# A change to a kernel

A Trainium2 kernel in raw Bass. Each change is traced through the code before it is run; then its result is given, and at the end why.

## The inputs

From the reference program:

~~~python
kernel_name = 'mk_decoder_preln_d1_seqx_r8_9f3df1'
~~~

The reference program's inputs, by name, type and shape:

~~~text
x: float32 [16, 64, 512]
ctx_4096: float32 [16, 64, 512]
L0_attn_Wq: float32 [4096, 512]
L0_attn_bq: float32 [4096]
L0_attn_Wk: float32 [1024, 512]
L0_attn_bk: float32 [1024]
L0_attn_Wv: float32 [1024, 512]
L0_attn_bv: float32 [1024]
L0_attn_Wo: float32 [512, 4096]
L0_attn_M: float32 [8, 128, 128]
L0_attn_z: float32 [8, 128]
L0_xattn_Wq: float32 [512, 4096]
L0_xattn_Wk: float32 [512, 512]
L0_xattn_Wv: float32 [512, 512]
L0_xattn_Wo: float32 [4096, 512]
L0_ffn_router_weight: float32 [64, 512]
L0_ffn_router_bias: float32 [64]
L0_ffn_expert_bias: float32 [64, 512]
~~~

## The kernel

This version passes the check below. Parts that the changes do not touch are left out, as marked.

~~~python
import concourse.bass as bass
from concourse import mybir
from contextlib import ExitStack
def decoder_layer(
    nc: bass.Bass,
    x_in: bass.AP,
    ctx_in: bass.AP,
    attn_Wq: bass.AP,
    attn_bq: bass.AP,
    attn_Wo: bass.AP,
    attn_M: bass.AP,
    attn_z: bass.AP,
# ... lines 13 to 20 left out
):
    F = mybir.dt.float32
    R = mybir.dt.float32r
# ... lines 24 to 26 left out
    P = 128
    B, S, D = x_in.shape
    NT = B * S // P
    KC = D // P
    NTOK = B * S
    HALF = NTOK // 2
    H = attn_Wq.shape[0] // P
    MH = attn_M.shape[0]
    GREP = H // MH
    KV = x_Wk.shape[1] // P
    GH = H // KV
    NE = router_w.shape[0]
    SCALE = float(P) ** -0.5
    LN_EPS = 1e-5
    DEN_EPS = 1e-6
    assert (NT, KC, H, MH, KV, GH, NE) == (8, 4, 32, 8, 4, 8, 64)
    x_tiles = x_in.rearrange("b s d -> (b s) d").rearrange("(t p) d -> p t d", p=P)
    ctx_tiles = ctx_in.rearrange("b s d -> (b s) d").rearrange("(t p) d -> p t d", p=P)
    out_tiles = out.rearrange("b s d -> (b s) d").rearrange("(t p) d -> p t d", p=P)
    wqa_heads = attn_Wq.rearrange("(m g p) k -> g p m k", g=GREP, p=P)[0]
    bq_heads = attn_bq.rearrange("(a m g p) -> g a m p", a=1, g=GREP, p=P)[0]
    woa_heads = attn_Wo.rearrange("(o p) (m c) -> m p o c", p=P, m=MH)
    mem_heads = attn_M.rearrange("m d e -> d m e")
    wk_rows = x_Wk.rearrange("(k p) n -> p k n", p=P)
    wv_rows = x_Wv.rearrange("(k p) n -> p k n", p=P)
    wq_rows = x_Wq.rearrange("(k p) n -> p k n", p=P)
    wo_rows = x_Wo.rearrange("(h p) n -> p h n", p=P)
    keys_dram = nc.dram_tensor("keys_dram", (KV, 2, P, NTOK), F, kind="Internal").ap()
    vals_dram = nc.dram_tensor("vals_dram", (2, NTOK, KV * P), F, kind="Internal").ap()
    ctx = ExitStack()
    with ctx:
        def sb(name, shape, dt=F, stack=ctx):
# ... lines 59 to 68 stand in the diff
        rden = sb("rden", [P, 2, 4])
        stats = sb("stats", [P, 6])
        meanvar = sb("meanvar", [P, 2])
        vareps = sb("vareps", [P, 1])
        rstd = sb("rstd", [P, 1])
        negmax = sb("negmax", [P, 2, 4])
        rowsum = sb("rowsum", [P, 2, 4])
# ... lines 76 to 82 stand in the diff
        wofold = sb("wofold", [P, 2, KC, P], F, first)
        wofT = sb("wofT", [P, 2, D], R, first)
        memT = sb("memT", [P, 2, P], R, first)
        mem = sb("mem", [P, MH // 2, P], F, first)
        xn = sb("xn", [P, 2, D], F, first)
        kvout = sb("kvout", [P, 2, D], F, first)
# ... lines 89 to 95 stand in the diff
        v_ring = sb("v_ring", [P, 2, 2, 2, P], R, second)
        probs = sb("probs", [P, 2, 4, P], F, second)
        pT = sb("pT", [P, 2, 2, 4 * P], R, second)
        second.close()
        bank = [ctx.enter_context(nc.psum_tensor(f"bank{i}", [P, 512], F)) for i in range(8)]
        ctxT = regA[:, :, :].rearrange("p a (k n) -> p a k n", k=KC)
        sigT = regA[:, :, :].rearrange("p a (m n) -> p a m n", m=MH)
        wq = regA[:, :, :].rearrange("p a (h k n) -> p a h k n", h=GH, k=KC)
        wkv1 = regB[:, :, :].rearrange("p a (w k n) -> p a w k n", w=2, k=KC)
        memwo = regB[:, :, :].rearrange("p a (m n) -> p a m n", m=MH)
        wqaT = regC[:, :, :].rearrange("p a (m k n) -> p a m k n", m=MH, k=KC)
        wkv2 = regC[:, :, :].rearrange("p a (w k n) -> p a w k n", w=2, k=KC)
        wo = regC[:, :, :].rearrange("p a (h n) -> p a h n", h=GH)
        ctx_raw = raw16[:, :].rearrange("p (t n) -> p t n", t=NT)
        woa_raw = raw16[:, :].rearrange("p (r o g n) -> p r o g n", r=2, o=KC, g=GREP)
        wo_raw = raw16[:, :].rearrange("p (h n) -> p h n", h=GH)
        wkv_raw = rawk[:, :].rearrange("p (w k n) -> p w k n", w=2, k=KC)
        wqa_raw = rawk[:, :].rearrange("p (m n) -> p m n", m=MH)
        bq_all = rawk[:, 0:MH * P].rearrange("p (m n) -> p m n", m=MH)
        z_all = rawk[:, MH * P:2 * MH * P].rearrange("p (m n) -> p m n", m=MH)
        kv_slots = (qneg[:, :], qb[:, :], kvout[:, 0, :], kvout[:, 1, :])
        e_xn = raw16[:, 0:2 * D].rearrange("p (r n) -> p r n", r=2)
        e_xnT = raw16[:, 2 * D:4 * D].rearrange("p (r k n) -> p r k n", r=2, k=KC)
        e_out = raw16[:, 4 * D:6 * D].rearrange("p (r n) -> p r n", r=2)
        def e_xn_of(e):
            return probs[:, 0, :, :].rearrange("p c n -> p (c n)") if e == NT - 1 else e_xn[:, e % 2, :]
        def e_out_of(e):
            return probs[:, 1, :, :].rearrange("p c n -> p (c n)") if e == NT - 1 else e_out[:, e % 2, :]
        rout_rows = raw16[0:NE, 5 * D:6 * D]
        expert = raw16[:, 6 * D:7 * D]
        routT = raw16[:, 7 * D:7 * D + KC * NE].rearrange("p (k n) -> p k n", k=KC)
        wq_flat = wq_raw[:, :, :].rearrange("p k n -> p (k n)")
        small = wq_flat[:, 0:10 * NE].rearrange("p (r w n) -> p r w n", r=2, w=5)
        e_both = regA[:, 0, 0:2 * D].rearrange("p (a n) -> p a n", a=2)
        e_wT = regA[:, 1, 0:2 * P].rearrange("p (r n) -> p r n", r=2)
        e_split = regA[:, 1, 2 * P:4 * P].rearrange("p (r n) -> p r n", r=2)
        rout_b = wq_flat[:, 14 * NE:15 * NE]
        top = wq_flat[:, 15 * NE:16 * NE].rearrange("p (r w n) -> p r w n", r=2, w=4)
        ctx_loaded = [sem(f"ctx_loaded{i}") for i in range(5)]
        wkv_loaded = [[sem(f"wv_loaded{i}") for i in range(2)], [sem(f"wk_loaded{i}") for i in range(2)]]
        x_loaded = [sem(f"x_loaded{i}") for i in range(4)]
        rows_loaded = sem("rows_loaded")
        mem_loaded = sem("mem_loaded")
        wqa_loaded = [sem(f"wqa_loaded{i}") for i in range(4)]
        woa_loaded = [sem(f"woa_loaded{i}") for i in range(2)]
        expert_loaded = sem("expert_loaded")
        consts_set = sem("consts_set")
        tr_done = sem("tr_done")
        tr_hi = sem("tr_hi")
# ... lines 145 to 180 left out
        q_saved = sem("q_saved")
# ... lines 182 to 184 left out
        exp_done = sem("exp_done")
        probs_ready = sem("probs_ready")
        pT_done = sem("pT_done")
        pT_hi = sem("pT_hi")
        pT_lo = sem("pT_lo")
        pv_done = sem("pv_done")
        oT_hi = sem("oT_hi")
        oT_lo = sem("oT_lo")
# ... lines 193 to 195 left out
        routT_ready = sem("routT_ready")
        e_xn_ready = sem("e_xn_ready")
        e_tr_done = sem("e_tr_done")
        e_xnT_ready = sem("e_xnT_ready")
        logits_done = sem("logits_done")
        logits_saved = sem("logits_saved")
# ... lines 202 to 208 left out
        e_wT_done = sem("e_wT_done")
        e_wT_ready = sem("e_wT_ready")
        mix_done = sem("mix_done")
        e_scaled = sem("e_scaled")
        e_out_ready = sem("e_out_ready")
# ... lines 214 to 220 left out
        def tr_mem(m):
            return TR_MEM + 2 * m
        def mm_query(i):
            return MM_MEM + (max(2 * i - 1, 0) if i <= MH else MH + i)
        def mm_memwo(m):
            return MM_MEM + 2 * m + 2
        def mm_act_count(k):
            in_memory = min(max((k - MM_MEM) // 2, 0), MH)
            return min(k + 1, MM_MEM) + in_memory + max(k + 1 - MM_VLAT, 0)
        def mm_dve_count(k):
            return min(max(k + 1 - MM_MEM, 0), MM_VLAT - MM_MEM)
        def tr_bank(k):
            return bank[k % 2]
        def mm_bank(k):
            if k in [mm_query(i) for i in range(0, MH, 2)]:
                return bank[7]
            return bank[2 + k % 2]
        def sig_bank(i):
# ... lines 239 to 246 stand in the diff
        TAKEN = -3.0e38
        block = ctx.enter_context(nc.Block())
        @block.sync
        def _(sp):
            def load_ctx(i):
                sp.dma_start(ctx_raw[:, 2 * i:2 * i + 2, :], ctx_tiles[:, 2 * i:2 * i + 2, :])\
                  .then_inc(ctx_loaded[i], 16)
            def load_wkv(w, halves=(0, 1)):
                for i in halves:
                    sp.dma_start(wkv_raw[:, w, 2 * i:2 * i + 2, :], (wv_rows, wk_rows)[w][:, 2 * i:2 * i + 2, :])\
                      .then_inc(wkv_loaded[w][i], 16)
            sp.dma_start(ctx_raw[:, 0, :], ctx_tiles[:, 0, :]).then_inc(ctx_loaded[0], 16)
            load_wkv(0, (0,))
            sp.dma_start(ctx_raw[:, 1, :], ctx_tiles[:, 1, :]).then_inc(ctx_loaded[4], 16)
            load_wkv(0, (1,))
            for i in range(1, 4):
                load_ctx(i)
            load_wkv(1)
            for i in range(4):
                sp.dma_start(resid[:, 2 * i:2 * i + 2, :], x_tiles[:, 2 * i:2 * i + 2, :])\
                  .then_inc(x_loaded[i], 16)
            sp.dma_start(mem[:, :, :], mem_heads[:, 0:MH // 2, :]).then_inc(mem_loaded, 16)
            for i in range(4):
                if i % 2 == 0:
                    sp.wait_ge(wkv_lo, 2 * i + KC)
# ... lines 272 to 288 left out
            sp.dma_start(wo_raw, wo_rows[:, 0:GH, :]).then_inc(wo_loaded, 16)
# ... lines 290 to 312 left out
            def step(g, t, last, first_step=False):
                n = 8 * g + t
                if not (last and t >= 5):
                    if not first_step:
# ... lines 317 to 323 left out
                if t == 1:
                    sp.wait_ge(wo_lo, 8 * g + 8)
                    sp.dma_start(wo_raw, wo_rows[:, bass.ds(8 * g + 8, GH), :]).then_inc(wo_loaded, 16)
                if 1 <= t <= 4:
                    j = t - 1
                    sp.wait_ge(wq_lo, 4 * g + 4 + j)
                    sp.dma_start(wq_raw[:, :, :],
                                 wq_rows[:, :, bass.ds((g + 1) * (GH * P) + 2 * j * P, 2 * P)])\
                      .then_inc(wq_loaded, 16)
            step(0, 0, False, True)
            with sp.Fori(0, KV - 1) as g:
# ... lines 335 to 337 left out
            def store(t):
                sp.wait_ge(e_out_ready, t + 1)
                sp.dma_start(out_tiles[:, t, :], e_out_of(t)).then_inc(out_written[t % 2], 16)
            for t in range(1, NT):
                step(KV - 1, t, True)
                if t >= 3:
                    store(t - 3)
                if t == 1:
                    sp.wait_ge(wo_lo, KV * GH)
                    sp.dma_start(rout_rows, router_w).then_inc(expert_loaded, 16)
                    sp.dma_start(rout_b, router_b.rearrange("(a n) -> a n", a=1).broadcast_to([P, NE]))\
                      .then_inc(expert_loaded, 16)
                    for part in range(2):
                        sp.dma_start(expert[part * NE:(part + 1) * NE, :], expert_b).then_inc(expert_loaded, 16)
# ... lines 352 to 356 left out
        def _(pool):
            nc.gpsimd.memset(neg_half[:, :], -0.5).then_inc(consts_set, 1)
            nc.gpsimd.memset(ident[:, :], 0.0).then_inc(consts_set, 1)
            pool.wait_ge(consts_set, 2)
            nc.gpsimd.affine_select(out=ident[:, :], in_=ident[:, :], compare_op=ALU.not_equal, fill=1.0,
# ... lines 362 to 368 left out
            for m in range(MH):
                pool.wait_ge(woa_loaded[m % 2], 16 * (m // 2 + 1))
                w = woa_raw[:, m % 2, :, :, :]
                nc.gpsimd.tensor_tensor(w[:, :, 0:2, :], w[:, :, 0:2, :], w[:, :, 2:4, :], ALU.add)\
# ... lines 373 to 376 left out
                nc.gpsimd.tensor_tensor(wofold[:, m % 2, :, :], w[:, :, 0, :], w[:, :, 1, :], ALU.add)\
# ... lines 378 to 381 left out
        def _(pe):
# ... lines 383 to 392 left out
            def transpose_rows(k, rows):
                tr_free(k)
                for c in range(KC):
                    last = nc.tensor.transpose(tr_bank(k)[:, c * P:(c + 1) * P],
                                               rows[:, c * P:(c + 1) * P], ident[:, :])
                last.then_inc(tr_done, 1)
            def product(k, left, right):
                mm_free(k)
                terms = [(a, b, c) for c in range(KC) for a, b in PARTS]
                for i, (a, b, c) in enumerate(terms):
                    last = nc.tensor.matmul(mm_bank(k)[:, :], left(a, c), right(b, c),
                                            start=i == 0, stop=i == len(terms) - 1)
                last.then_inc(mm_done, 1)
            def context_transposes(i, tiles=None):
                pe.wait_ge(ctx_loaded[i], 16)
                for t in tiles or (2 * i, 2 * i + 1):
                    transpose_rows(TR_CTX + t, ctx_raw[:, t, :])
            def keys(k, wkv, srcT, half, g):
                product(k,
                        lambda a, c: wkv[:, a, 1, c, g * P:(g + 1) * P],
                        lambda b, c: srcT[:, b, c, half * HALF:(half + 1) * HALF])
# ... lines 414 to 420 stand in the diff
                    context_transposes(1)
                pe.wait_ge(tr_used, TR_CTX + t + 1)
                pe.wait_ge(wkv_lo, c + 1)
                for i, (a, b) in enumerate(PARTS):
                    last = nc.tensor.matmul(mm_bank(MM_VCTX + t)[:, :], ctxT[:, a, c, t * P:(t + 1) * P],
                                            wkv1[:, b, 0, c, :], start=c == 0 and i == 0,
                                            stop=c == KC - 1 and i == 2)
                if c == KC - 1:
                    last.then_inc(mm_done, 1)
            for t in range(2, NT):
                pe.wait_ge(tr_used, TR_CTX + t + 1)
                values(MM_VCTX + t, wkv1, ctxT, t)
                if t < 4:
                    context_transposes(t)
            def memory_wq(m):
                if m % 2 == 0:
                    pe.wait_ge(wqa_loaded[m // 2], 16)
# ... lines 438 to 442 left out
            pe.wait_ge(wkv_lo, 2 * KC)
            for i in range(NT):
# ... lines 445 to 450 left out
                keys(MM_KCTX + i, wkv1, ctxT, i // KV, i % KV)
# ... lines 452 to 457 left out
            def sig_transposes(i):
# ... lines 459 to 461 left out
                for j in range(4):
                    last = nc.tensor.transpose(sig_bank(i)[:, j * P:(j + 1) * P],
                                               sig[:, i % 3, j * P:(j + 1) * P], ident[:, :])
                last.then_inc(sig_tr_done, 1)
            def memory_transposes(m):
# ... lines 467 to 470 left out
                nc.tensor.transpose(tr_bank(k)[:, 0:P], mem[:, m % 4, :], ident[:, :]).then_inc(tr_done, 1)
            def wo_transposes(m):
# ... lines 473 to 475 left out
                for c in range(KC):
                    last = nc.tensor.transpose(tr_bank(k)[:, c * P:(c + 1) * P],
                                               wofold[:, m % 2, c, :], ident[:, :])
# ... lines 479 to 524 left out
            pe.wait_ge(wkv_lo, 3 * KC)
# ... lines 526 to 532 left out
            pe.wait_ge(wkv_lo, 4 * KC)
            for i in range(NT):
                keys(MM_KLAT + i, wkv2, xnT, i // KV, i % KV)
            def queries(k_bank, head, half, done):
                for i, (c, (a, b)) in enumerate((c, ab) for c in range(KC) for ab in PARTS):
                    last = nc.tensor.matmul(k_bank[:, :], wq[:, a, head, c, :],
                                            xnT[:, b, c, half * HALF:(half + 1) * HALF],
                                            start=i == 0, stop=i == 3 * KC - 1)
                last.then_inc(done, 1)
            for h in range(GH):
                k = MM_XQ + h
                mm_free(k)
                if h % 2 == 0:
                    pe.wait_ge(wq_lo, h // 2 + 1)
                queries(mm_bank(k), h, 0, mm_done)
            def project(g, t, parity, release):
                n = 8 * g + t
                pe.wait_ge(oT_lo, 2 * n + 2)
                pe.wait_ge(proj_added, n + 1)
                for h in range(GH):
                    if t == 0:
                        pe.wait_ge(wo_lo, 8 * g + h + 1)
                    for i, (a, b) in enumerate(PARTS):
                        last = nc.tensor.matmul(bank[7][:, :], oT[:, parity, a, h, :], wo[:, b, h, :],
                                                start=h == 0 and i == 0, stop=h == GH - 1 and i == 2)
# ... lines 558 to 608 stand in the diff
                n = 8 * g + t
                half = t // 4
                if first_step:
                    pe.wait_ge(mm_act, mm_act_count(MM_XQ + GH - 1))
                    pe.wait_ge(tr_used, TR_X2 + NT)
                elif t % 4 == 0:
# ... lines 615 to 624 stand in the diff
                                                .rearrange("p h s -> p (h s)"),
                                                k_ring[:, t % 4, :, bb * S:(bb + 1) * S],
                                                start=True, stop=True)
                    last.then_inc(scores_done, 1)
                def next_queries(u):
                    if last_group and t >= 4:
                        return
                    k = 16 * g + 2 * t + u
                    if first_step and u == 0:
                        pe.wait_ge(sig_lo, 2 * NT)
                    else:
                        pe.wait_ge(q_saved, k)
                    head = 2 * (t % 4) + u
                    if t >= 4 and u == 0:
                        pe.wait_ge(wq_lo, 4 * g + 4 + t - 3)
                    queries(bank[6], head, 1 - half, q_done)
                next_queries(0)
                if not first_step:
                    if t == 0:
                        project(g - 1, 7, 1, True)
                    else:
                        project(g, t - 1, (t - 1) % 2, False)
                if last_group and t >= 2:
                    expert_transposes(t - 2)
                if last_group and t >= 3:
# ... lines 650 to 663 stand in the diff
                    expert_mix(t - 3)
                next_queries(1)
                pe.wait_ge(v_lo, n + 1)
                for bb in range(2):
                    pe.wait_ge(pT_lo, 2 * n + bb + 1)
                    if first_step:
# ... lines 670 to 679 stand in the diff
                    last.then_inc(pv_done, 1)
            step(0, 0, False, True)
            with pe.Fori(0, KV - 1) as g:
                for t in range(1, NT):
                    step(g, t, False)
                step(g + 1, 0, False)
            for t in range(1, NT):
                step(KV - 1, t, True)
            project(KV - 1, NT - 1, 1, False)
            expert_transposes(NT - 2)
            expert_weights(NT - 3)
            expert_mix(NT - 3)
            expert_logits(NT - 2)
            expert_transposes(NT - 1)
            expert_logits(NT - 1)
            for e in (NT - 2, NT - 1):
                expert_weights(e)
                expert_mix(e)
        @block.scalar
        def _(act):
            def high(dst, src):
                return nc.scalar.copy(dst, src)
            def wq_high(g, j):
                act.wait_ge(wq_loaded, 16 * (4 * g + j + 1))
                high(wq[:, 0, 2 * j:2 * j + 2, :, :],
                     wq_raw[:, :, :].rearrange("p k (h n) -> p h k n", h=2)).then_inc(wq_hi, 1)
            def v_high(g, t):
                act.wait_ge(v_loaded[t % 2], 32 * (4 * g + t // 2 + 1))
                high(v_ring[:, t % 2, :, 0, :], v_raw[:, t % 2, :, :]).then_inc(v_hi, 1)
            def wo_high(g, h):
                high(wo[:, 0, h, :], wo_raw[:, h, :]).then_inc(wo_hi, 1)
            def save_queries(k_bank, half, head, saved):
                nc.scalar.mul(qT[:, half, :, head, :], k_bank[:, :].rearrange("p (b s) -> p b s", b=8), SCALE)\
                    .then_inc(saved, 1)
            def tr_high(k, dst, src=None):
                act.wait_ge(tr_done, k + 1)
                high(dst, tr_bank(k)[:, :] if src is None else src).then_inc(tr_hi, 1)
            def blocks(k):
                return tr_bank(k)[:, :].rearrange("p (c n) -> p c n", c=KC)
            def wkv_high(w, wkv, loads, chunks=range(KC)):
                for c in chunks:
                    if c % 2 == 0:
                        act.wait_ge(wkv_loaded[w][c // 2], 16 * loads)
                    high(wkv[:, 0, w, c, :], wkv_raw[:, w, c, :]).then_inc(wkv_hi, 1)
            def ctx_high(t):
                tr_high(TR_CTX + t, ctxT[:, 0, :, t * P:(t + 1) * P], blocks(TR_CTX + t))
            def save_kv(k, n, dst):
# ... lines 727 to 729 left out
                nc.scalar.copy(kv_slots[n % 4], mm_bank(k)[:, :]).then_inc(mm_act, 1)
                act.wait_ge(mm_act, mm_act_count(k))
                act.dma_start(dst, kv_slots[n % 4]).then_inc(kv_written[n % 4], 16)
            def save_key(k, n, s, i):
                g, half = i % KV, i // KV
# ... lines 735 to 767 left out
            def memory_step(i):
                if 1 <= i <= MH:
                    act.wait_ge(mm_done, mm_memwo(i - 1) + 1)
                    high(memwo[:, 0, i - 1, :], mm_bank(mm_memwo(i - 1))[:, :]).then_inc(mm_act, 1)
# ... lines 772 to 781 left out
                if i >= 2:
# ... lines 783 to 786 left out
                    high(sigT[:, 0, 4 * quad:4 * quad + 4, (tile % 4) * P:(tile % 4 + 1) * P],
# ... lines 788 to 811 left out
                if t in (0, 3):
                    latent_high(6 + t // 3)
            for t in range(4, NT):
                save_latent_values(t)
            for half in range(2):
                for i in range(KV * half, KV * half + KV):
                    save_key(MM_KLAT + i, 24 + i, 1, i)
                wq_high(0, 2 + half)
            for h in range(GH):
                k = MM_XQ + h
                act.wait_ge(mm_done, k + 1)
                save_queries(mm_bank(k), 0, h, mm_act)
                if h == 0:
                    act.wait_ge(wo_loaded, 16)
                wo_high(0, h)
                if h == 5:
                    v_high(0, 0)
            def save_expert_xn(e):
# ... lines 830 to 842 stand in the diff
                high(e_both[:, 0, :], expert).then_inc(expert_hi, 1)
            def expert_exp(e):
                act.wait_ge(e_max_ready, e + 1)
                nc.scalar.activation(small[:, e % 2, 1, :], small[:, e % 2, 0, :], ACT.Exp,
                                     bias=top[:, e % 2, 1, 0:1], accum_out=top[:, e % 2, 2, 0:1])\
                    .then_inc(e_exp_done, 1)
            def step(g, t, last_group, first_step=False):
                n = 8 * g + t
                half = t // 4
                for bb in range(2):
                    act.wait_ge(negmax_ready, 2 * n + bb + 1)
                    if not first_step:
                        act.wait_ge(pT_done, 2 * n - 1 + bb)
                    for p in range(4):
                        last = nc.scalar.activation(probs[:, bb, p, :], bank[bb][:, p * P:(p + 1) * P], ACT.Exp,
                                                    bias=negmax[:, bb, p:p + 1],
                                                    accum_out=rowsum[:, bb, p:p + 1])
                    last.then_inc(exp_done, 1)
                def save_next(u):
                    if last_group and t >= 4:
                        return
                    act.wait_ge(q_done, 16 * g + 2 * t + u + 1)
                    save_queries(bank[6], 1 - half, 2 * (t % 4) + u, q_saved)
                save_next(0)
                if not (last_group and t == 7):
                    if not first_step:
                        act.wait_ge(pv_done, 2 * n)
                    v_high(g, t + 1)
                if not last_group and 2 <= t <= 5:
                    act.wait_ge(q_done, 16 * g + 2 * (t - 2) + 2)
                    wq_high(g + 1, t - 2)
                if t == 0 and not first_step:
                    act.wait_ge(wo_loaded, 16 * g + 16)
                    for h in range(GH):
                        if h < GH - 1:
                            act.wait_ge(wo_used, (GH - 1) * (g - 1) + h + 1)
                        else:
                            act.wait_ge(proj_done, 8 * g)
                        wo_high(g, h)
                if last_group and t >= 2:
                    save_expert_xn(t - 2)
                if last_group and t >= 3:
                    save_expert_weights(t - 3)
                for bb in range(2):
# ... lines 887 to 893 stand in the diff
                    high(oT[:, t % 2, 0, :, bb * S:(bb + 1) * S],
                         bank[4 + bb][:, :].rearrange("p (h s) -> p h s", h=GH)).then_inc(oT_hi, 1)
                if last_group and t == 1:
                    expert_high()
                if last_group and t >= 2:
                    expert_exp(t - 2)
            step(0, 0, False, True)
            with act.Fori(0, KV - 1) as g:
                for t in range(1, NT):
                    step(g, t, False)
                step(g + 1, 0, False)
            for t in range(1, NT):
                step(KV - 1, t, True)
            save_expert_xn(NT - 2)
            save_expert_weights(NT - 3)
            save_expert_xn(NT - 1)
            expert_exp(NT - 2)
# ... lines 911 to 914 left out
        def _(dve):
# ... lines 916 to 920 left out
            def low(dst, src, high):
                return nc.vector.tensor_tensor(dst, src, high.bitcast(F), ALU.subtract)
            def blocks(k):
                return tr_bank(k)[:, :].rearrange("p (c n) -> p c n", c=KC)
            def tr_low(k, dst, src, high):
                dve.wait_ge(tr_hi, k + 1)
                low(dst, src, high).then_inc(tr_used, 1)
            def normalise(k, src, dst, done):
                settled(nc.vector.bn_stats(stats[:, :], src))
                settled(nc.vector.bn_aggr(meanvar[:, :], stats[:, :]))
                nc.vector.tensor_scalar(vareps[:, :], meanvar[:, 1:2], LN_EPS, None, ALU.add)\
# ... lines 932 to 935 left out
            def wkv_low(w, wkv, n, chunks=range(KC)):
                for c in chunks:
                    dve.wait_ge(wkv_hi, n + c + 1)
                    low(wkv[:, 1, w, c, :], wkv_raw[:, w, c, :], wkv[:, 0, w, c, :]).then_inc(wkv_lo, 1)
# ... lines 940 to 944 left out
            wkv_low(1, wkv1, KC)
            def norm_x(t):
# ... lines 947 to 950 left out
                normalise(t, resid[:, t, :], xn[:, t % 2, :], xn_ready)
# ... lines 952 to 969 left out
            def memory_step(i):
                quad = i % 2
                if i < 2 * NT:
# ... lines 973 to 976 left out
                    nc.vector.tensor_tensor(qb[:, :].rearrange("p (m n) -> p m n", m=4),
                                            mm_bank(k)[:, :].rearrange("p (m n) -> p m n", m=4),
                                            bq_all[:, 4 * quad:4 * quad + 4, :], ALU.add).then_inc(mm_dve, 1)
                if 1 <= i <= 2 * NT:
# ... lines 981 to 993 left out
                    settled(nc.vector.tensor_scalar(r, r, DEN_EPS, None, ALU.add))
                    nc.vector.reciprocal(r, r).then_inc(rden_ready, 1)
                if 1 <= i <= MH:
                    k = mm_memwo(i - 1)
                    dve.wait_ge(mm_act, mm_act_count(k))
                    low(memwo[:, 1, i - 1, :], mm_bank(k)[:, :], memwo[:, 0, i - 1, :]).then_inc(mm_dve, 1)
                if i < 2 * NT:
# ... lines 1001 to 1003 left out
                    nc.vector.scalar_tensor_tensor(out=sig[:, i % 3, :], in0=qb[:, :], scalar=0.0,
                                                   in1=qneg[:, :], op0=ALU.max, op1=ALU.add)\
# ... lines 1006 to 1010 left out
                if i >= 2:
# ... lines 1012 to 1014 left out
                    low(sigT[:, 1, place[0], place[1]], sig_bank(i - 2)[:, :].rearrange("p (m n) -> p m n", m=4),
                        sigT[:, 0, place[0], place[1]]).then_inc(sig_lo, 1)
            def add_memory(t):
                dve.wait_ge(y_done, t + 1)
                nc.vector.tensor_tensor(resid[:, t, :], resid[:, t, :], y_bank(t)[:, :], ALU.add)\
# ... lines 1020 to 1023 left out
                normalise(NT + t, resid[:, t, :], xn[:, t % 2, :], xn_ready)
# ... lines 1025 to 1033 left out
            for t in range(6, NT):
                add_memory(t)
                x_low(TR_X2 + t - 2, t - 2)
                wkv_low(t - 6, wkv2, (t - 4) * KC)
            for t in range(6, NT):
                x_low(TR_X2 + t, t)
            def wq_low(g, j):
                dve.wait_ge(wq_hi, 4 * g + j + 1)
                low(wq[:, 1, 2 * j:2 * j + 2, :, :], wq_raw[:, :, :].rearrange("p k (h n) -> p h k n", h=2),
                    wq[:, 0, 2 * j:2 * j + 2, :, :]).then_inc(wq_lo, 1)
            def v_low(g, t):
                dve.wait_ge(v_hi, 8 * g + t + 1)
                low(v_ring[:, t % 2, :, 1, :], v_raw[:, t % 2, :, :], v_ring[:, t % 2, :, 0, :]).then_inc(v_lo, 1)
            def wo_low(g, h):
                dve.wait_ge(wo_hi, 8 * g + h + 1)
                low(wo[:, 1, h, :], wo_raw[:, h, :], wo[:, 0, h, :]).then_inc(wo_lo, 1)
            for j in range(4):
                wq_low(0, j)
            for h in range(GH):
                wo_low(0, h)
                if h == 5:
                    v_low(0, 0)
# ... lines 1056 to 1062 stand in the diff
                if e == NT - 1:
                    dve.wait_ge(pT_done, 2 * KV * NT)
                elif e >= 2:
                    dve.wait_ge(e_tr_done, e - 1)
                    dve.wait_ge(e_out_ready, e - 1)
                normalise(2 * NT + e, resid[:, e, :], e_xn_of(e), e_xn_ready)
            def expert_low():
                dve.wait_ge(expert_hi, 1)
                low(e_both[:, 1, :], expert, e_both[:, 0, :]).then_inc(expert_lo, 1)
            def expert_max(e):
# ... lines 1073 to 1079 stand in the diff
                    .then_inc(e_max_ready, 1)
                nc.vector.match_replace(rest, top[:, r, 0, :], logits, TAKEN).then_inc(e_rest_ready, 1)
            def expert_top(e):
                r = e % 2
                expd, chosen, rest = (small[:, r, i, :] for i in range(1, 4))
                rsum = top[:, r, 2, 1:2]
                dve.wait_ge(e_exp_done, e + 1)
                dve.wait_ge(e_rest_ready, e + 1)
                nc.vector.scalar_tensor_tensor(out=chosen, in0=rest, scalar=TAKEN, in1=expd,
                                               op0=ALU.is_equal, op1=ALU.mult, accum_out=top[:, r, 3, 0:1])
                settled(nc.vector.reciprocal(rsum, top[:, r, 2, 0:1]))
                if e >= 2:
                    dve.wait_ge(e_wT_done, e - 1)
                settled(nc.vector.tensor_scalar(e_split[:, r, 0:NE], chosen, rsum, None, ALU.mult))
                nc.vector.scalar_tensor_tensor(out=e_split[:, r, NE:2 * NE], in0=chosen, scalar=rsum,
                                               in1=e_split[:, r, 0:NE].bitcast(F),
                                               op0=ALU.mult, op1=ALU.subtract).then_inc(e_w_ready, 1)
                nc.vector.tensor_tensor(top[:, r, 2, 2:3], top[:, r, 3, 0:1], rsum, ALU.mult)\
                    .then_inc(e_sum_ready, 1)
            def scale_expert(e):
                if 2 <= e < NT - 1:
                    dve.wait_ge(out_written[e % 2], 16 * (e // 2))
                dve.wait_ge(e_sum_ready, e + 1)
                nc.vector.scalar_tensor_tensor(out=e_out_of(e), in0=e_xn_of(e),
                                               scalar=top[:, e % 2, 2, 2:3], in1=resid[:, e, :],
                                               op0=ALU.mult, op1=ALU.add).then_inc(e_scaled, 1)
# ... lines 1106 to 1112 stand in the diff
                for bb in range(2):
                    dve.wait_ge(scores_done, 2 * n + bb + 1)
                    nc.vector.tensor_reduce(negmax[:, bb, :], bank[bb][:, :].rearrange("p (c n) -> p c n", c=4),
                                            axis=AX, op=ALU.max, negate=True).then_inc(negmax_ready, 1)
                if last_group and t >= 2:
                    expert_norm(t - 2)
                for bb in range(2):
                    dve.wait_ge(exp_done, 2 * n + bb + 1)
                    nc.vector.reciprocal(rrow[:, bb, :], rowsum[:, bb, :]).then_inc(rrow_ready, 1)
                    dve.wait_ge(rrow_ready, 2 * n + bb + 1)
                    nc.vector.tensor_tensor(probs[:, bb, :, :], probs[:, bb, :, :],
                                            rrow[:, bb, :].unsqueeze(2).broadcast_to([P, 4, P]),
                                            ALU.mult).then_inc(probs_ready, 1)
                if not (last_group and t == 7):
                    v_low(g, t + 1)
                if not last_group and 2 <= t <= 5:
                    wq_low(g + 1, t - 2)
                if t == 0 and not first_step:
                    for h in range(GH):
                        wo_low(g, h)
                if not first_step:
                    dve.wait_ge(proj_done, n)
                    rows = resid[:, (t - 1) % NT, :]
# ... lines 1136 to 1151 stand in the diff
                    low(oT[:, t % 2, 1, :, cols], bank[4 + bb][:, :].rearrange("p (h s) -> p h s", h=GH),
                        oT[:, t % 2, 0, :, cols]).then_inc(oT_lo, 1)
                if last_group and t == NT - 1:
# ... lines 1155 to 1160 stand in the diff
                    step(g, t, False)
                step(g + 1, 0, False)
            for t in range(1, NT):
                step(KV - 1, t, True)
            dve.wait_ge(proj_done, KV * NT)
            nc.vector.tensor_tensor(resid[:, NT - 1, :], resid[:, NT - 1, :], bank[7][:, :], ALU.add)\
                .then_inc(proj_added, 1)
            expert_norm(NT - 1)
            expert_max(NT - 2)
            scale_expert(NT - 3)
            add_mix(NT - 3)
            expert_top(NT - 2)
            expert_max(NT - 1)
            scale_expert(NT - 2)
            expert_top(NT - 1)
            add_mix(NT - 2)
            scale_expert(NT - 1)
            add_mix(NT - 1)
# ... lines 1179 to 1197 left out
~~~

## The check

Each version is built for the chip and then run in the instruction-level simulator with its race detector on. The run must end, and the outputs must be finite and agree with the reference within bounds. A version can fail by a data race, a semaphore race, a deadlock, NaN or inf, wrong values, a read of memory that it has not written, or a refusal by the build. The simulator fills memory that was never written with NaN and refuses most reads of bytes that still belong to an earlier tile.

## Change 1, to the kernel above

~~~diff
--- before.py
+++ after.py
@@ -59,10 +59,14 @@
             return stack.enter_context(nc.sbuf_tensor(name, shape, dt))
         def sem(name):
             return ctx.enter_context(nc.semaphore(name))
-        resid = sb("resid", [P, NT, D])
         xnT = sb("xnT", [P, 2, KC, NTOK], R)
         regA = sb("regA", [P, 2, 4096], R)
+        lower = ExitStack()
+        rawk = sb("rawk", [P, 4096], F, lower)
+        lower.close()
+        oT = sb("oT", [P, 2, 2, GH, P], R)
         regC = sb("regC", [P, 2, 4096], R)
+        resid = sb("resid", [P, NT, D])
         raw16 = sb("raw16", [P, 4096])
         ident = sb("ident", [P, P])
         neg_half = sb("neg_half", [P, 1])
@@ -76,7 +80,6 @@
         rrow = sb("rrow", [P, 2, 4])
         first = ExitStack()
         regB = sb("regB", [P, 2, 4096], R, first)
-        rawk = sb("rawk", [P, 4096], F, first)
         sig = sb("sig", [P, 3, 4 * P], F, first)
         qneg = sb("qneg", [P, 4 * P], F, first)
         qb = sb("qb", [P, 4 * P], F, first)
@@ -89,7 +92,6 @@
         first.close()
         second = ExitStack()
         qT = sb("qT", [P, 2, 8, GH, S], F, second)
-        oT = sb("oT", [P, 2, 2, GH, P], R, second)
         wq_raw = sb("wq_raw", [P, KC, 2 * P], F, second)
         k_ring = sb("k_ring", [P, 4, 2, P], F, second)
         v_raw = sb("v_raw", [P, 2, 2, P], F, second)
@@ -239,8 +241,8 @@
             return bank[5 + i % 2]
         def outputs_in(i):
             return {MH + 1: (0,), MH + 3: (1,), MH + 5: (2,), MH + 7: (3,), MH + 8: (4,), MH + 9: (5,)}.get(i, ())
-        def e_banks(e):
-            return {0: (1, 0), NT - 2: (1, 0), NT - 1: (3, 2)}.get(e, (6, 6))
+        def mix_bank(e):
+            return bank[2] if e == 0 else bank[6]
         def y_bank(t):
             return bank[4] if t % 2 else bank[7]
         PARTS = ((0, 0), (0, 1), (1, 0))
@@ -414,7 +416,12 @@
             def values(k, wkv, srcT, t):
                 product(k, lambda a, c: srcT[:, a, c, t * P:(t + 1) * P],
                         lambda b, c: wkv[:, b, 0, c, :])
+            def spin(count):
+                for i in range(count):
+                    nc.tensor.transpose(bank[7][:, (i % 4) * P:(i % 4 + 1) * P], ident[:, :], ident[:, :])
+            spin(9)
             context_transposes(0, (0,))
+            spin(5)
             context_transposes(4, (1,))
             for t, c in ((0, 0), (0, 1), (1, 0), (1, 1), (0, 2), (1, 2), (0, 3), (1, 3)):
                 if (t, c) == (0, 3):
@@ -558,51 +565,49 @@
                     if release and h < GH - 1:
                         last.then_inc(wo_used, 1)
                 last.then_inc(proj_done, 1)
-            attended = 2 * KV * NT
-            QUERIES = 2 * KV * GH - GH
-            def router_transposes(t):
+            def router_transposes():
                 pe.wait_ge(expert_loaded, 64)
-                pe.wait_ge(oT_lo, 2 * (8 * (KV - 1) + t))
                 for c in range(KC):
-                    last = nc.tensor.transpose(bank[5][:, c * NE:(c + 1) * NE],
+                    last = nc.tensor.transpose(bank[3][:, c * NE:(c + 1) * NE],
                                                rout_rows[:, c * P:(c + 1) * P], ident[0:NE, 0:NE])
                 last.then_inc(routT_done, 1)
             def expert_transposes(e):
                 pe.wait_ge(e_xn_ready, e + 1)
-                pe.wait_ge(oT_lo, min(2 * (8 * (KV - 1) + e + 2) - 1, attended))
                 if e:
                     pe.wait_ge(e_xnT_ready, e)
+                if e == 2:
+                    pe.wait_ge(e_out_ready, 1)
                 for c in range(KC):
-                    last = nc.tensor.transpose(bank[4][:, c * P:(c + 1) * P],
+                    last = nc.tensor.transpose(bank[2][:, c * P:(c + 1) * P],
                                                e_xn_of(e)[:, c * P:(c + 1) * P], ident[:, :])
                 last.then_inc(e_tr_done, 1)
             def expert_logits(e):
                 pe.wait_ge(e_xnT_ready, e + 1)
-                pe.wait_ge(oT_lo, min(2 * (8 * (KV - 1) + e + 2), attended))
                 if e:
                     pe.wait_ge(logits_saved, e)
+                else:
+                    pe.wait_ge(routT_ready, 1)
                 for c in range(KC):
-                    last = nc.tensor.matmul(bank[5][:, 0:NE], e_xnT[:, e % 2, c, :], routT[:, c, :],
+                    last = nc.tensor.matmul(bank[3][:, 0:NE], e_xnT[:, e % 2, c, :], routT[:, c, :],
                                             start=c == 0, stop=c == KC - 1)
                 last.then_inc(logits_done, 1)
             def expert_weights(e):
                 pe.wait_ge(e_w_ready, e + 1)
-                if e in (0, NT - 2):
-                    pe.wait_ge(exp_done, min(2 * (8 * (KV - 1) + e + 3) + 2, attended))
-                elif e == NT - 1:
-                    pe.wait_ge(pT_lo, attended)
-                elif e == 1:
-                    pe.wait_ge(q_saved, QUERIES)
-                else:
-                    pe.wait_ge(e_out_ready, e)
-                nc.tensor.transpose(bank[e_banks(e)[0]][:, 0:P], e_split[:, e % 2, :].bitcast(F), ident[:, :])\
+                if e:
+                    pe.wait_ge(e_wT_ready, e)
+                nc.tensor.transpose(bank[3][:, P:2 * P], e_split[:, e % 2, :].bitcast(F), ident[:, :])\
                     .then_inc(e_wT_done, 1)
             def expert_mix(e):
                 pe.wait_ge(e_wT_ready, e + 1)
                 if e == 0:
                     pe.wait_ge(expert_lo, 1)
+                    pe.wait_ge(e_xnT_ready, 2)
+                if e == 1:
+                    pe.wait_ge(q_saved, 2 * KV * GH - GH)
+                if e >= 2:
+                    pe.wait_ge(e_out_ready, e)
                 for a in range(2):
-                    last = nc.tensor.matmul(bank[e_banks(e)[1]][:, :], e_wT[:, e % 2, :], e_both[:, a, :],
+                    last = nc.tensor.matmul(mix_bank(e)[:, :], e_wT[:, e % 2, :], e_both[:, a, :],
                                             start=a == 0, stop=a == 1)
                 last.then_inc(mix_done, 1)
             def step(g, t, last_group, first_step=False):
@@ -615,10 +620,8 @@
                     pe.wait_ge(q_saved, 16 * g + 2 * t)
                 pe.wait_ge(k_loaded[t % 4], 16 * (2 * g + half + 1))
                 for bb in range(2):
-                    if last_group and t == 4:
-                        pe.wait_ge((e_out_ready, e_wT_ready)[bb], 1)
                     if not first_step:
-                        pe.wait_ge(exp_done, 2 * n - 1 + bb)
+                        pe.wait_ge(pT_lo, 2 * n - 1 + bb)
                     for p in range(4):
                         last = nc.tensor.matmul(bank[bb][:, p * P:(p + 1) * P],
                                                 qT[:, half, (2 * t + bb) % 8, 2 * p:2 * p + 2, :]
@@ -650,14 +653,12 @@
                     expert_weights(t - 3)
                 for bb in range(2):
                     pe.wait_ge(probs_ready, 2 * n + bb + 1)
-                    if not first_step:
-                        pe.wait_ge(pT_lo, 2 * n - 1 + bb)
                     for p in range(4):
-                        last = nc.tensor.transpose(bank[2 + bb][:, p * P:(p + 1) * P],
+                        last = nc.tensor.transpose(bank[bb][:, p * P:(p + 1) * P],
                                                    probs[:, bb, p, :], ident[:, :])
                     last.then_inc(pT_done, 1)
                 if last_group and t == 1:
-                    router_transposes(t)
+                    router_transposes()
                 if last_group and t >= 2:
                     expert_logits(t - 2)
                 if last_group and t >= 3:
@@ -670,10 +671,6 @@
                         pe.wait_ge(y_used, NT)
                     else:
                         pe.wait_ge(oT_lo, 2 * n - 1 + bb)
-                    if last_group and t == 1 and bb == 1:
-                        pe.wait_ge(routT_ready, 1)
-                    if last_group and t >= 2:
-                        pe.wait_ge((e_xnT_ready, logits_saved)[bb], t - 1)
                     for i, (a, b) in enumerate(PARTS):
                         last = nc.tensor.matmul(bank[4 + bb][:, :], v_ring[:, t % 2, bb, a, :],
                                                 pT[:, bb, b, :], start=i == 0, stop=i == 2)
@@ -830,13 +827,13 @@
                 act.wait_ge(e_tr_done, e + 1)
                 if e >= 2:
                     act.wait_ge(logits_done, e - 1)
-                nc.scalar.copy(e_xnT[:, e % 2, :, :], bank[4][:, :].rearrange("p (k n) -> p k n", k=KC))\
+                nc.scalar.copy(e_xnT[:, e % 2, :, :], bank[2][:, :].rearrange("p (k n) -> p k n", k=KC))\
                     .then_inc(e_xnT_ready, 1)
             def save_expert_weights(e):
                 act.wait_ge(e_wT_done, e + 1)
                 if e >= 2:
                     act.wait_ge(mix_done, e - 1)
-                nc.scalar.copy(e_wT[:, e % 2, :], bank[e_banks(e)[0]][:, 0:P]).then_inc(e_wT_ready, 1)
+                nc.scalar.copy(e_wT[:, e % 2, :], bank[3][:, P:2 * P]).then_inc(e_wT_ready, 1)
             def expert_high():
                 act.wait_ge(expert_loaded, 64)
                 act.wait_ge(q_done, 16 * (KV - 1) + 2)
@@ -887,7 +884,7 @@
                     act.wait_ge(pT_done, 2 * n + bb + 1)
                     if not first_step:
                         act.wait_ge(pv_done, 2 * n - 1 + bb)
-                    high(pT[:, bb, 0, :], bank[2 + bb][:, :]).then_inc(pT_hi, 1)
+                    high(pT[:, bb, 0, :], bank[bb][:, :]).then_inc(pT_hi, 1)
                 save_next(1)
                 for bb in range(2):
                     act.wait_ge(pv_done, 2 * n + bb + 1)
@@ -1056,7 +1053,7 @@
             nc.vector.tensor_copy(stats[:, 0:1], meanvar[:, 0:1]).then_inc(proj_added, 1)
             def save_router():
                 dve.wait_ge(routT_done, 1)
-                nc.vector.tensor_copy(routT, bank[5][:, 0:KC * NE].rearrange("p (k n) -> p k n", k=KC))\
+                nc.vector.tensor_copy(routT, bank[3][:, 0:KC * NE].rearrange("p (k n) -> p k n", k=KC))\
                     .then_inc(routT_ready, 1)
             def expert_norm(e):
                 dve.wait_ge(proj_added, 8 * (KV - 1) + e + 2)
@@ -1073,7 +1070,7 @@
                 r = e % 2
                 logits, rest = small[:, r, 0, :], small[:, r, 3, :]
                 dve.wait_ge(logits_done, e + 1)
-                nc.vector.tensor_tensor(logits, bank[5][:, 0:NE], rout_b, ALU.add).then_inc(logits_saved, 1)
+                nc.vector.tensor_tensor(logits, bank[3][:, 0:NE], rout_b, ALU.add).then_inc(logits_saved, 1)
                 dve.wait_ge(logits_saved, e + 1)
                 settled(nc.vector.max(top[:, r, 0, :], logits))
                 nc.vector.tensor_scalar(top[:, r, 1, 0:1], top[:, r, 0, 0:1], -1.0, None, ALU.mult)\
@@ -1106,7 +1103,7 @@
             def add_mix(e):
                 dve.wait_ge(e_scaled, e + 1)
                 dve.wait_ge(mix_done, e + 1)
-                nc.vector.tensor_tensor(e_out_of(e), e_out_of(e), bank[e_banks(e)[1]][:, :], ALU.add)\
+                nc.vector.tensor_tensor(e_out_of(e), e_out_of(e), mix_bank(e)[:, :], ALU.add)\
                     .then_inc(e_out_ready, 1)
             def step(g, t, last_group, first_step=False):
                 n = 8 * g + t
@@ -1136,16 +1133,13 @@
                     nc.vector.tensor_tensor(rows, rows, bank[7][:, :], ALU.add).then_inc(proj_added, 1)
                 for bb in range(2):
                     dve.wait_ge(pT_hi, 2 * n + bb + 1)
-                    low(pT[:, bb, 1, :], bank[2 + bb][:, :], pT[:, bb, 0, :]).then_inc(pT_lo, 1)
+                    low(pT[:, bb, 1, :], bank[bb][:, :], pT[:, bb, 0, :]).then_inc(pT_lo, 1)
                 if last_group and t == 1:
                     save_router()
                 if last_group and t == 2:
                     expert_low()
                 if last_group and t >= 2:
                     expert_max(t - 2)
-                if last_group and t >= 3:
-                    scale_expert(t - 3)
-                    add_mix(t - 3)
                 for bb in range(2):
                     dve.wait_ge(oT_hi, 2 * n + bb + 1)
                     cols = slice(bb * S, (bb + 1) * S)
@@ -1155,6 +1149,9 @@
                     expert_norm(t - 1)
                 if last_group and t >= 2:
                     expert_top(t - 2)
+                if last_group and t >= 3:
+                    scale_expert(t - 3)
+                    add_mix(t - 3)
             step(0, 0, False, True)
             with dve.Fori(0, KV - 1) as g:
                 for t in range(1, NT):
~~~

### Trace

1. Hunks in order.
- Allocation: `resid` moves after `regC`. `rawk` goes into a stack `lower` that closes at once, and `oT` is allocated next. Both leave `first` and `second`.
- `e_banks` is replaced by `mix_bank`: bank 2 for e = 0, else bank 6.
- `spin(9)` and `spin(5)` add PE transposes of `ident` into bank 7.
- Router and logits move from bank 5 to bank 3, expert transposes from bank 4 to bank 2, and the weight transpose to bank 3 columns 128:256. Their waits are replaced.
- Scores now wait `pT_lo` instead of `exp_done`, and the t == 4 waits go.
- Probability transposes move from bank 2+bb to bank bb, and their `pT_lo` wait goes.
- The waits in front of PV on `routT_ready`, `e_xnT_ready` and `logits_saved` go.
- ACT and DVE readers follow the new banks.
- On DVE, `scale_expert(t - 3)` and `add_mix(t - 3)` move from before the `oT` low copies to after `expert_top(t - 2)`.

2. Space and aliasing. `rawk` is 4096·4 = 16384 bytes, and `oT` is 2·2·8·128·4 = 16384 bytes. Before, `regB` and `qT` (32768 bytes each) opened the two stacks, and `rawk` and `oT` followed at the same offset. Now that pair lies below, and everything after it in both stacks shifts down by 16384. So `wq_raw` still lies over `sig`, and `k_ring` over `sig` and `qneg`. The totals do not change. Is the first `oT` write ordered after the last `rawk` read? PE passes `pe.wait_ge(wkv_lo, 4 * KC)` before the latent keys, and ACT writes `oT` only after `pv_done`. Ordered.

3. Spin. `ident` is an fp32 [128, 128] tile and the output is 128 columns of one bank, which is legal. Nobody reads those results, and later groups in bank 7 begin with a start flag. The Trainium skill's TensorE page states that matmuls complete in program order, so the repeated writes to the same columns are ordered. The wait for `ident` is in left-out lines: the printed `context_transposes` has none, so it lies in lines 383 to 392, either at the top or inside `tr_free`. If it is inside `tr_free`, the spin would precede it; this cannot be settled here.

4. Attention banks. At step n, PE writes scores to bank bb, DVE reduces it, and ACT reads it for exp and signals `exp_done`. DVE waits for that before `probs_ready`, and PE waits `probs_ready` before transposing into bank bb. ACT's `high` follows `pT_done`, and DVE's `low` follows `pT_hi`. The next scores wait `pT_lo, 2 * n - 1 + bb`: for n = 25 that is 49 and 50, exactly step 24's two increments. PE has already passed those counts before step 24's PV. No race and no cycle.

5. Bank 2. At t = 3, `expert_transposes(1)` writes it, ACT copies it, and `expert_mix(0)` waits `e_xnT_ready, 2` before writing there. At t = 4, `expert_transposes(2)` waits `e_out_ready, 1`, set by `add_mix(0)` at the end of DVE step 3. Closed. In bank 6, `expert_mix(1)` waits `q_saved` 2·4·8 − 8 = 56, the last query saved. Closed.

6. Bank 3. At t = 3, PE runs `expert_weights(0)` into columns 128:256, then the probability transposes, then `expert_logits(1)` into columns 0:64. ACT reads columns 128:256 in `save_expert_weights(0)`, after `save_expert_xn(1)`. Does the logits write wait for that read? Its waits are `e_xnT_ready, 2` and `logits_saved, 1`. The first comes from the ACT instruction before the read, the second from DVE one step earlier. `e_wT_ready, 1` is waited only later, in `expert_mix(0)`. So PE's write and ACT's read of one bank and the same quadrants are unordered, on disjoint columns. The Trainium skill's PSUM page says such a pair collides when simultaneous.
At t = 3 eight fp32 transposes stand between the two PE instructions, so actual overlap is possible rather than certain. A similar pair occurs in the tail: `expert_weights(6)` on PE against `expert_max(7)` reading bank 3 on DVE.

7. The DVE move. `add_mix` is the only printed incrementer of `e_out_ready`, once per call. Who waits on it earlier on the same queue? `expert_norm(e)` for 2 <= e < NT - 1 has
`dve.wait_ge(e_out_ready, e - 1)`.
- First trip, t = 4: `expert_norm(2)` needs 1, and `add_mix(0)` ran at the end of t = 3. Met.
- Middle, t = 6: `expert_norm(4)` needs 3, and `add_mix(0..2)` ran at t = 3, 4, 5. Met.
- t = 7: `expert_norm(5)` needs 4, and `add_mix(0..3)` ran by the end of t = 6. Met.

8. The last step has a second norm. After the `oT` low copies come `if last_group and t == NT - 1:` and `expert_norm(t - 1)`, that is e = 6. NT is 8, so e is not NT - 1, and the `elif e >= 2` branch is taken: `e_tr_done >= 5` and `e_out_ready >= 5`.
Up to that point `add_mix` has run for e = 0, 1, 2, 3, so the count is 4. The fifth increment is `add_mix(4)`. Before the change it stood after `expert_max(5)`, ahead of this norm. Now it stands after `expert_top(5)`, behind it.
DVE's queue is in order, so it waits for an increment that only its own later instruction gives. Can another engine supply it? PE and SP only wait on `e_out_ready` in the printed lines, and ACT does not use it.

9. What stops with it. The norm never starts, so `e_xn_ready` stays at 6. PE reaches the tail and halts in `expert_transposes(6)`, which waits for 7. ACT halts in `save_expert_xn(6)`, and SP in `store(4)`, which needs `e_out_ready` 5. Every engine is stuck, on every schedule.

10. Other effects of the move. At t = 3 to 6 the sequence `expert_top(t-2)`, `scale_expert(t-3)`, `add_mix(t-3)` uses `top` and `small` slots of opposite parity, so no value is overwritten. PE's `expert_mix(t-3)` needs `e_out_ready` t − 3, which the previous step has set. Only the t = 7 pair breaks.

11. Weighing. The self-wait in `expert_norm(6)` is certain: 5 needed, 4 reachable. The bank 3 pair comes earlier in program order, but it touches disjoint columns and is only a possible overlap, so a race report ahead of the hang is the second possibility. The forecast is that the run stops for ever in the last group's step 7.

Verdict before the run: it deadlocks (chance of passing: 3 in 100).

### Result

The version failed with a data race.

~~~text
PsumBankConflict: PSUM bank conflict (core 0): PE WRITE(bank3) and the earlier Activation READ(bank3) both use PSUM bank 3, partitions 0-31, and nothing orders them: the earlier instruction is Activation instruction #725 and engine PE is only synchronized with Activation instructions through #724.
Prior Instruction I-4580 : ACT TensorCopy wait:S[e_wT_done]>=1 out=[dt.float32r@regA_set+4096:[[8192, 128], [1, 128]]] in=[dt.float32@bank3_set+128:[[512, 128], [1, 128]]]  update:S[e_wT_ready]++1
Current Instruction I-3080 :  PE Matmult wait:S[logits_saved]>=1 out=[dt.float32@bank3_set:[[512, 128], [1, 64]]] in=[dt.float32@raw16_set+3584:[[4096, 128], [1, 64]], dt.float32@raw16_set+1536:[[4096, 128], [1, 128]]] start_tensor_calc=True stop_tensor_calc=False tile_size=(128, 128) tile_position=(0, 0) 
~~~

## Trying a fix

Step 6 found it: Activation #725, I-4580, reads `bank3` at +128 for `e_wT_ready`, while PE's I-3080 writes columns 0:64 after `logits_saved` 1. `expert_logits` must wait for that copy, `expert_weights(6)` for `logits_saved` 8, and step 8's `expert_norm(6)` must follow `add_mix(4)`.

~~~diff
--- before.py
+++ after.py
@@ -586,4 +586,5 @@
                 if e:
                     pe.wait_ge(logits_saved, e)
+                    pe.wait_ge(e_wT_ready, min(e, NT - 2))
                 else:
                     pe.wait_ge(routT_ready, 1)
@@ -596,4 +597,6 @@
                 if e:
                     pe.wait_ge(e_wT_ready, e)
+                if e == NT - 2:
+                    pe.wait_ge(logits_saved, NT)
                 nc.tensor.transpose(bank[3][:, P:2 * P], e_split[:, e % 2, :].bitcast(F), ident[:, :])\
                     .then_inc(e_wT_done, 1)
@@ -1146,6 +1149,4 @@
                     low(oT[:, t % 2, 1, :, cols], bank[4 + bb][:, :].rearrange("p (h s) -> p h s", h=GH),
                         oT[:, t % 2, 0, :, cols]).then_inc(oT_lo, 1)
-                if last_group and t == NT - 1:
-                    expert_norm(t - 1)
                 if last_group and t >= 2:
                     expert_top(t - 2)
@@ -1153,4 +1154,6 @@
                     scale_expert(t - 3)
                     add_mix(t - 3)
+                if last_group and t == NT - 1:
+                    expert_norm(t - 1)
             step(0, 0, False, True)
             with dve.Fori(0, KV - 1) as g:
~~~

Each logits write now follows the weight copy before it. The cap at 6 matters: `expert_logits(7)` precedes `expert_weights(6)`, so a wait for 7 would never end. `expert_weights(6)` waits for `expert_max(7)`, whose logits are already issued. `expert_norm(6)` then finds `e_out_ready` at 5 and its slot already read by `scale_expert(4)`. No space changes. The left-out waits and a third fault hidden by the first remain the risk; a pass is likely. Chance of passing: 85 in 100.

The patched version passed the check.

The run confirms that the patched version ends with right values and no report; it was not run on a chip. The patch cures the fault: every bank 3 logits write waits for the preceding weight copy. It gives up the overlap of `expert_logits` with that copy, of `expert_weights(6)` with the logits read, and an early `expert_norm(6)`. No run tested these three edits apart, so the latter two rest on the code and not on a run.

## Why change 1 failed

Two engines on one PSUM bank and quadrant need an order, disjoint columns included. The rule is in the message and on the Trainium skill's PSUM page. Before the change the lines were protected by separate banks: logits used bank 5, and weight transposes banks 1, 6 and 3.

A run on the chip could go wrong: that page gives `PSUM_COLLISION` and wrong read data when such accesses overlap. Whether these two overlap was not run.

The trace in hindsight. Step 6 reached the exact pair; step 11 went wrong in ranking it. It called the pair "only a possible overlap" and put the hang first because that is certain. The check asks whether anything orders two accesses, not whether they coincide. The printed waits of `expert_logits(1)` can be met before ACT's copy, so the missing order is certain too. It lies at t = 3, while the self-wait lies at t = 7. Step 6's remark about disjoint columns and the eight transposes in between gives no order either.

The hang of steps 8 and 9 recounts correctly, but no run showed it, since the race came first. The patched version lacks it, because `expert_norm(t - 1)` now follows `add_mix(t - 3)` in the last step.

Step 6's tail pair, `expert_weights(6)` against `expert_max(7)`, was also unordered and never reported; `pe.wait_ge(logits_saved, NT)` orders it in the patched version.

Step 2's shift down by 16384 holds only relative to the start of each stack. The space below the stacks grows by as much, so `sig` and `wq_raw` keep their addresses. Its conclusions on overlap and totals stand.

To carry over. When a change puts two uses into one PSUM bank, check every pair of accesses by different engines to the same quadrant of it, reads against reads included, for waits that order them, whatever the columns. Rank a missing order by the step where it is met, not by the chance that the accesses overlap.
